# Start of the shared-expert sweep: split first load, and chunk 0's routing moved into its own gate/up trips

A Trainium2 kernel in raw Bass, reviewed for correctness before it was run.

## The reference

~~~python
import numpy as np
import jax
import jax.numpy as jnp
def _softmax(x, axis=-1):
    return jax.nn.softmax(x, axis=axis)
def _gelu(x):
    return jax.nn.gelu(x, approximate=True)
def _silu(x):
    return jax.nn.silu(x)
def _sigmoid(x):
    return jax.nn.sigmoid(x)
def _layernorm(x, axis=-1, eps=1e-05):
    m = jnp.mean(x, axis=axis, keepdims=True)
    v = jnp.var(x, axis=axis, keepdims=True)
    return (x - m) / jnp.sqrt(v + eps)
def _scatter_add(tgt, idx, src, axis=0):
    return tgt.at[idx].add(src)
def _segment_sum(src, seg, n):
    return jax.ops.segment_sum(src, seg, n)
kernel_name = 'mk_recurrent_d1_jaxref_r2_116360'
def setup_inputs(seed: int=0):
    np.random.seed(seed)
    _w = jnp.asarray
    def _L0_attn_setup():
        import jax, jax.numpy as jnp
        import numpy as np
        def log_g(x):
            return jnp.where(x >= 0, jnp.log(jax.nn.relu(x) + 0.5), -jax.nn.softplus(-x))
        def _reference_tuple_inner(x, W1, b1, W2, b2, init_h):
            B, S, _ = x.shape
            Din = init_h.shape[0]
            proj = x @ W1 + b1
            hidden, forget_gate, input_gate = jnp.split(proj, 3, axis=-1)
            diff = jax.nn.softplus(-forget_gate) - jax.nn.softplus(-input_gate)
            log_coeffs = -jax.nn.softplus(diff)
            log_val_coeffs = -jax.nn.softplus(-diff)
            log_values = log_val_coeffs + log_g(hidden)
            prev_log_hidden = jnp.broadcast_to(log_g(init_h), (B, 1, Din))
            log_values = jnp.concatenate([prev_log_hidden, log_values], axis=1)
            log_coeffs = jnp.pad(log_coeffs, ((0, 0), (1, 0), (0, 0)))
            a_star = jnp.cumsum(log_coeffs, axis=1)
            log_h = a_star + jax.lax.cumlogsumexp(log_values - a_star, axis=1)
            out_h = jnp.exp(log_h[:, -S:])
            next_hidden = out_h[:, -1:]
            next_log_hidden = log_h[:, -1:]
            out = out_h @ W2 + b2
            return (out, next_hidden, next_log_hidden)
        key = jax.random.key(seed)
        ks = jax.random.split(key, 6)
        B, S, D, Din = (4, 2048, 512, 1024)
        x = jax.random.normal(ks[0], (B, S, D), jnp.float32)
        s1 = 1.0 / np.sqrt(D)
        W1 = jax.random.normal(ks[1], (D, 3 * Din), jnp.float32) * s1
        b1 = jax.random.normal(ks[2], (3 * Din,), jnp.float32) * s1
        b1 = b1.at[Din:2 * Din].add(1.0)
        s2 = 1.0 / np.sqrt(Din)
        W2 = jax.random.normal(ks[3], (Din, D), jnp.float32) * s2
        b2 = jax.random.normal(ks[4], (D,), jnp.float32) * s2
        init_h = jax.random.normal(ks[5], (Din,), jnp.float32)
        return {'x': x, 'W1': W1, 'b1': b1, 'W2': W2, 'b2': b2, 'init_h': init_h}
    _L0_attn_in = _L0_attn_setup()
    def _L0_ffn_setup():
        import jax, jax.numpy as jnp
        import numpy as np
        H = 512
        I = 1024
        E = 32
        B, S = (4, 1024)
        def _grouped_mm(a, w, group_sizes):
            return jax.lax.ragged_dot(a, w, group_sizes)
        def _swiglu(x, gw, uw, dw):
            return jax.nn.silu(x @ gw) * (x @ uw) @ dw
        key = jax.random.key(seed)
        ks = jax.random.split(key, 8)
        scale = 0.02
        inp = {'hidden_states': jax.random.normal(ks[0], (B, S, H), dtype=jnp.float32), 'gate_w': jax.random.normal(ks[1], (H, E), dtype=jnp.float32) * scale, 'shared_gate_w': jax.random.normal(ks[2], (H, I), dtype=jnp.float32) * scale, 'shared_up_w': jax.random.normal(ks[3], (H, I), dtype=jnp.float32) * scale, 'shared_down_w': jax.random.normal(ks[4], (I, H), dtype=jnp.float32) * scale, 'routed_gate_w': jax.random.normal(ks[5], (E, H, I), dtype=jnp.float32) * scale, 'routed_up_w': jax.random.normal(ks[6], (E, H, I), dtype=jnp.float32) * scale, 'routed_down_w': jax.random.normal(ks[7], (E, I, H), dtype=jnp.float32) * scale}
        return inp
    _L0_ffn_in = _L0_ffn_setup()
    _d = {'L0_attn_x': _L0_attn_in['x'], 'L0_attn_W1': _L0_attn_in['W1'], 'L0_attn_b1': _L0_attn_in['b1'], 'L0_attn_W2': _L0_attn_in['W2'], 'L0_attn_b2': _L0_attn_in['b2'], 'L0_attn_init_h': _L0_attn_in['init_h'], 'L0_ffn_gate_w': _L0_ffn_in['gate_w'], 'L0_ffn_shared_gate_w': _L0_ffn_in['shared_gate_w'], 'L0_ffn_shared_up_w': _L0_ffn_in['shared_up_w'], 'L0_ffn_shared_down_w': _L0_ffn_in['shared_down_w'], 'L0_ffn_routed_gate_w': _L0_ffn_in['routed_gate_w'], 'L0_ffn_routed_up_w': _L0_ffn_in['routed_up_w'], 'L0_ffn_routed_down_w': _L0_ffn_in['routed_down_w']}
    _x0 = _d['L0_attn_x']
    _d['L0_attn_x'] = jax.random.normal(jax.random.fold_in(jax.random.key(seed), 1), (8, 1024, 512), dtype=_x0.dtype)
    del _x0
    return _d
def reference(L0_attn_x, L0_attn_W1, L0_attn_b1, L0_attn_W2, L0_attn_b2, L0_attn_init_h, L0_ffn_gate_w, L0_ffn_shared_gate_w, L0_ffn_shared_up_w, L0_ffn_shared_down_w, L0_ffn_routed_gate_w, L0_ffn_routed_up_w, L0_ffn_routed_down_w):
    def _L0_attn_ref(x, W1, b1, W2, b2, init_h):
        import jax, jax.numpy as jnp
        import numpy as np
        def log_g(x):
            return jnp.where(x >= 0, jnp.log(jax.nn.relu(x) + 0.5), -jax.nn.softplus(-x))
        def _reference_tuple_inner(x, W1, b1, W2, b2, init_h):
            B, S, _ = x.shape
            Din = init_h.shape[0]
            proj = x @ W1 + b1
            hidden, forget_gate, input_gate = jnp.split(proj, 3, axis=-1)
            diff = jax.nn.softplus(-forget_gate) - jax.nn.softplus(-input_gate)
            log_coeffs = -jax.nn.softplus(diff)
            log_val_coeffs = -jax.nn.softplus(-diff)
            log_values = log_val_coeffs + log_g(hidden)
            prev_log_hidden = jnp.broadcast_to(log_g(init_h), (B, 1, Din))
            log_values = jnp.concatenate([prev_log_hidden, log_values], axis=1)
            log_coeffs = jnp.pad(log_coeffs, ((0, 0), (1, 0), (0, 0)))
            a_star = jnp.cumsum(log_coeffs, axis=1)
            log_h = a_star + jax.lax.cumlogsumexp(log_values - a_star, axis=1)
            out_h = jnp.exp(log_h[:, -S:])
            next_hidden = out_h[:, -1:]
            next_log_hidden = log_h[:, -1:]
            out = out_h @ W2 + b2
            return (out, next_hidden, next_log_hidden)
        return _reference_tuple_inner(x, W1, b1, W2, b2, init_h)[0]
    def _L0_ffn_ref(hidden_states, gate_w, shared_gate_w, shared_up_w, shared_down_w, routed_gate_w, routed_up_w, routed_down_w):
        import jax, jax.numpy as jnp
        import numpy as np
        H = 512
        I = 1024
        E = 32
        B, S = (4, 1024)
        def _grouped_mm(a, w, group_sizes):
            return jax.lax.ragged_dot(a, w, group_sizes)
        def _swiglu(x, gw, uw, dw):
            return jax.nn.silu(x @ gw) * (x @ uw) @ dw
        b, s, h = hidden_states.shape
        x = hidden_states.reshape(-1, h)
        shared_out = _swiglu(x, shared_gate_w, shared_up_w, shared_down_w)
        logits = x @ gate_w
        topk_ids = jnp.argmax(logits, axis=-1)
        topk_val = jnp.max(logits, axis=-1)
        scores = jax.nn.sigmoid(topk_val)[:, None]
        xs = x * scores
        tokens_per_expert = jnp.zeros((E,), jnp.int32).at[topk_ids].add(1)
        order = jnp.argsort(topk_ids)
        sorted_x = xs[order]
        g = _grouped_mm(sorted_x, routed_gate_w, tokens_per_expert)
        u = _grouped_mm(sorted_x, routed_up_w, tokens_per_expert)
        d = _grouped_mm(jax.nn.silu(g) * u, routed_down_w, tokens_per_expert)
        inv = jnp.argsort(order)
        routed_out = d[inv]
        return (shared_out + routed_out).reshape(b, s, h)
    x = L0_attn_x
    xn = _layernorm(x, axis=-1)
    s = _L0_attn_ref(xn, L0_attn_W1, L0_attn_b1, L0_attn_W2, L0_attn_b2, L0_attn_init_h)
    g = _silu(_L0_ffn_ref(xn, L0_ffn_gate_w, L0_ffn_shared_gate_w, L0_ffn_shared_up_w, L0_ffn_shared_down_w, L0_ffn_routed_gate_w, L0_ffn_routed_up_w, L0_ffn_routed_down_w))
    x = x + s * g
    return x
_drawn_inputs = setup_inputs
def setup_inputs(seed=0):
    import zlib
    import numpy as np
    out = dict(_drawn_inputs(seed))
    spreads = {}
    factors = {'L0_attn_W1': 4.117,
     'L0_attn_b1': 8.0,
     'L0_attn_b2': 8.0,
     'L0_attn_init_h': 8.0,
     'L0_ffn_gate_w': 3.762,
     'L0_ffn_routed_gate_w': 3.751,
     'L0_ffn_routed_up_w': 3.713,
     'L0_ffn_routed_down_w': 3.707,
     'L0_ffn_shared_gate_w': 3.348,
     'L0_ffn_shared_up_w': 3.277,
     'L0_ffn_shared_down_w': 3.277}
    for name, (base, spread) in spreads.items():
        noise = np.random.default_rng([zlib.crc32(name.encode()), seed]).standard_normal(out[name].shape)
        drawn = base * np.exp(spread * noise) if base else spread * noise
        out[name] = jnp.asarray(drawn.astype(out[name].dtype))
    for name, factor in factors.items():
        out[name] = (out[name] * factor).astype(out[name].dtype)
    return out
~~~

## The kernel before

This version passed the check below.

Parts that the change does not touch are left out, as marked.

~~~python
from contextlib import ExitStack
import concourse.bass as bass
from concourse import mybir
ALU = mybir.AluOpType
ACT = mybir.ActivationFunctionType
F32 = mybir.dt.float32
F32R = mybir.dt.float32r
BF16 = mybir.dt.bfloat16
I32 = mybir.dt.int32
U32 = mybir.dt.uint32
AX_X = mybir.AxisListType.X
P = 128
CHUNK = 512
TILES = CHUNK // P
EPS = 1e-5
UNIT = 32
PIECE = 384
SIZES = (8, 10, 12)
class Shapes:
    def __init__(self, x, W1, gate_w, sgw):
        self.B, self.S, self.D = x.shape
        self.T = self.B * self.S
# ... lines 23 to 33 left out
class Kit:
# ... lines 35 to 41 left out
    def sb(self, name, shape, dt=F32):
        return self.ctx.enter_context(self.nc.sbuf_tensor(name, shape, dt))
    def ps(self, name, shape, dt=F32):
        return self.ctx.enter_context(self.nc.psum_tensor(name, shape, dt))
    def sem(self, name):
        self.sems.append(self.nc.alloc_semaphore(name))
# ... lines 48 to 50 left out
def matmul_pairs(pe, out, w, x, start, stop):
    pe.matmul(out, w[0], x[0], start=start, stop=False)
    pe.matmul(out, w[0], x[1], start=False, stop=False)
    return pe.matmul(out, w[1], x[0], start=False, stop=stop)
def round_hi(act, hi, raw, done):
    act.activation(hi, raw, ACT.Copy).then_inc(done, 1)
def leave_lo(eng, lo, raw, hi, done):
    eng.tensor_tensor(lo, raw, hi, ALU.subtract).then_inc(done, 1)
def at_least(eng, sem, value):
    if not isinstance(value, int) or value > 0:
        eng.wait_ge(sem, value)
FIRST_PIECE, FIRST_UNIT, FIRST_THIRD, FULL, LAST = range(5)
def shared_sweep(nc, z, x, gate_w, sgw, suw, sdw, xT, xT_dram, xs_dram, ss_dram, onehot, ident, tok_dram,
                 slot, token, plan, b1, b1s, init_h, i0):
    NT, T = z.NT, z.T
    N = NT * z.E
    KD, NI, E, D, I, NCH = z.KD, z.NI, z.E, z.D, z.I, z.NCH
# ... lines 68 to 70 left out
    with ExitStack() as ctx:
# ... lines 72 to 75 left out
        QC = I // TILES
# ... lines 77 to 112 left out
        TB = CHUNK // E
        pieces = [(t, min(t + TB, NT)) for t in range(0, NT, TB)]
        assert len(pieces) <= 4 and N <= TILES * D
        flat = lambda a: a.rearrange("p q d -> p (q d)")[:, 0:N]
        tot = flat(x_in[:, 0]).rearrange("p (e t) -> p e t", e=E)
        incl = flat(x_in[:, 1]).rearrange("p (e t) -> p e t", e=E)
        base = flat(xn[:]).rearrange("p (e t) -> p e t", e=E)
        cand = flat(x_in[:, 0]).rearrange("p (t e) -> p t e", e=E)
        before = k.sb("before", [P, P], BF16)
        ones = k.sb("ones", [P, P], BF16)
        count = k.sb("count", [P, E])
        count_i = k.sb("count_i", [P, E], I32)
        full_i = k.sb("full_i", [P, E], I32)
        last_i = k.sb("last_i", [P, E], I32)
        amount = k.sb("amount", [P, 3, E])
        before_next = k.sb("before_next", [P, 3, E])
        off = k.sb("off", [P, E])
        slot_f = k.sb("slot_f", [P, NT])
        fill = k.sb("fill", [P, P], I32)
        eps = k.sb("eps", [P, 1])
        h = k.sb("h_act", [P, 2, CHUNK])
        by_expert = h[0:2 * E, 0]
        hT = k.sb("hT", [P, 2, NI, CHUNK], F32R)
        psG = [k.ps(f"psG{i}", [P, CHUNK]) for i in range(2)]
        psU = [k.ps(f"psU{i}", [P, CHUNK]) for i in range(2)]
        psY = [k.ps(f"psY{i}", [P, D]) for i in range(2)]
        psT = k.ps("psT", [P, KD, P])
        psL = k.ps("psL", [2 * E, CHUNK])
        by_token = psT[:].rearrange("p k t -> p (k t)")[:, 0:TILES * 2 * E].rearrange("p (q e) -> p q e", q=TILES)
        def turned(c, q):
            if isinstance(c, int) and c == 0 and q > 0:
                return (psG[0], psG[1], psU[0])[q - 1][:].rearrange("p (k t) -> p k t", k=KD)
            return psT[:]
        x_loaded = [k.sem(f"x_loaded{j}") for j in range(2)]
        xs_stored = k.sem("xs_stored")
        xT_stored = [k.sem(f"xT_stored{j}") for j in range(2)]
        y_stored = [k.sem(f"y_stored{j}") for j in range(2)]
        stats_done = k.sem("stats_done")
        mv_done = k.sem("mv_done")
        std_done = k.sem("std_done")
        r0_done = k.sem("r0_done")
        newton = k.sem("newton")
        xn_done = k.sem("xn_done")
        xpose_done = k.sem("xpose_done")
        xhi_done = k.sem("xhi_done")
        xlo_done = k.sem("xlo_done")
        logits_mm = k.sem("logits_mm")
        by_expert_done = k.sem("by_expert_done")
        by_token_done = k.sem("by_token_done")
        logits_done = k.sem("logits_done")
        top_done = k.sem("top_done")
        topi_done = k.sem("topi_done")
        topf_done = k.sem("topf_done")
        onehot_done = k.sem("onehot_done")
        score_done = k.sem("score_done")
# ... lines 168 to 189 left out
        def chunks(eng, one):
# ... lines 191 to 197 left out
            for j in range(2):
                one(it * 2 + j, j, it, j == 0, False)
        def nxt(c, j, it):
            return c + 1, 1 - j, it + j
        def nxt2(c, j, it):
# ... lines 203 to 211 left out
        def _(sp):
            def load(c, j, it):
                at_least(sp, xs_stored, (c - 1) * 16)
                sp.dma_start(x_in[:, j], x_v[c]).then_inc(x_loaded[j], 16)
            def store_xT(c, j, it):
                sp.wait_ge(xlo_done, (c + 1) * TILES)
                sp.dma_start(xT_dram[c], xT[j][:].bitcast(F32)).then_inc(xT_stored[j], 16)
            def store_xs(c, j, it):
                sp.wait_ge(xs_done, (c + 1) * TILES)
                sp.dma_start(xs_v[c], x_in[:, j]).then_inc(xs_stored, 16)
            def one(c, j, it, more, more2):
                if more2 and not (isinstance(c, int) and c == 0):
                    load(*nxt2(c, j, it))
                if more:
                    store_xT(*nxt(c, j, it))
                for q in range(TILES):
                    if q == TILES // 2 and more:
                        store_xs(*nxt(c, j, it))
                    sp.wait_ge(y_copied, c * TILES + q + 1)
                    sp.dma_start(ss_t[c * TILES + q][:, 0:D], y[:, q % 2]).then_inc(y_stored[q % 2], 16)
            load(0, 0, 0)
            for n, key in enumerate(order):
                at_least(sp, w_lo, n - 1)
                sp.dma_start(parts[key][2], parts[key][1]).then_inc(w_loaded[key], 16)
                if n == 1:
                    load(1, 1, 0)
                elif key == (1, TILES - 1):
                    store_xT(0, 0, 0)
                    store_xs(0, 0, 0)
                    if NCH > 2:
                        load(2, 0, 1)
            sp.wait_ge(sort_const, 4)
            for s0, s1 in ((0, P), (P, z.ROWS)):
                sp.dma_start(tok_dram[s0 * P:s1 * P].rearrange("(s p) a -> s (p a)", p=P),
                             fill[0:s1 - s0]).then_inc(filled, 16)
            sp.dma_start(b1s[:], b1.rearrange("(g p) -> p g", p=P),
# ... lines 248 to 258 left out
        def _(pool):
            pool.iota(iota_e[:], [[1, E]], base=0, channel_multiplier=0,
                      allow_small_or_imprecise_dtypes=True).then_inc(const_done, 1)
            pool.memset(eps[:], EPS).then_inc(const_done, 1)
            pool.memset(ident[:], 0.0).then_inc(const_done, 1)
            pool.wait_ge(const_done, 3)
            pool.affine_select(out=ident[:], in_=ident[:], compare_op=ALU.not_equal, fill=1.0, base=0,
                               pattern=[[-1, P]], channel_multiplier=1).then_inc(const_done, 1)
            def prep(c, j, it):
                pool.wait_ge(r0_done, c + 1)
                settle(pool, settled)
                pool.tensor_scalar(vr[:], mv[:, j, :, 1], EPS, None, ALU.add).then_inc(newton, 1)
                pool.wait_ge(newton, c * 5 + 1)
                pool.tensor_tensor(vrr[:], vr[:], r0[:], ALU.mult).then_inc(newton, 1)
# ... lines 273 to 281 left out
            def scale(c, j, it):
# ... lines 283 to 289 left out
                for q in range(TILES):
                    pool.tensor_scalar(x_in[:, j, q], x_in[:, j, q], mv[:, j, q, 0:1], rs[:, q:q + 1],
                                       ALU.subtract, ALU.mult).then_inc(xs_done, 1)
            def one(c, j, it, more, more2):
                if more2:
                    prep(*nxt2(c, j, it))
# ... lines 296 to 309 left out
        def _(act):
            act.wait_ge(const_done, 4)
            def hi(key):
                act.wait_ge(w_loaded[key], 16)
                round_hi(act, parts[key][0][0], parts[key][2], w_hi)
            def roots(c, j, it):
                act.wait_ge(mv_done, (c + 1) * TILES)
                at_least(act, r0_done, c)
                act.activation(std[:], mv[:, j, :, 1], ACT.Sqrt, bias=eps[:, 0:1]).then_inc(std_done, 1)
            def x_hi(c, j, it, q):
                act.wait_ge(xpose_done, c * TILES + q + 1)
                if q == 0:
                    at_least(act, xT_stored[j], it * 16)
                    at_least(act, u_mm, (c - 1) * NI)
                act.activation(xT[j][:, 0, :, q * P:(q + 1) * P], turned(c, q), ACT.Copy).then_inc(xhi_done, 1)
            def scores(c, j, it):
                act.wait_ge(top_done, (c + 1) * TILES)
                at_least(act, rs_done, c)
                act.activation(score[:], top[:, :, 0], ACT.Sigmoid).then_inc(score_done, 1)
            def h_hi(c, b):
                act.wait_ge(h_done, c * NI + b + 1)
                if b == 0:
                    at_least(act, y_mm, c * TILES)
                act.activation(hT[:, 0, b], h[:, b % 2], ACT.Copy).then_inc(hhi_done, 1)
            def one(c, j, it, more, more2):
                for b in range(NI):
                    act.wait_ge(g_mm, c * NI + b + 1)
                    at_least(act, hhi_done, c * NI + b - 1)
                    at_least(act, hlo_done, c * NI + b - 1)
                    act.activation(h[:, b % 2], psG[b % 2][:], ACT.Silu).then_inc(sg_done, 1)
                    if b >= 1:
                        h_hi(c, b - 1)
                    if more and b % 2 == 0:
                        x_hi(*nxt(c, j, it), b // 2)
                    weights(c, b, hi)
                h_hi(c, NI - 1)
                if more2:
                    roots(*nxt2(c, j, it))
                for q in range(TILES):
                    act.wait_ge(y_mm, c * TILES + q + 1)
                    at_least(act, y_stored[q % 2], (c * (TILES // 2) + q // 2) * 16)
                    act.activation(y[:, q % 2], psY[q % 2][:], ACT.Copy).then_inc(y_copied, 1)
                    if more and q == 0:
                        scores(*nxt(c, j, it))
            roots(0, 0, 0)
            hi("router")
            for q in range(TILES):
                x_hi(0, 0, 0, q)
            hi((0, 0))
            hi((1, 0))
            roots(1, 1, 0)
            scores(0, 0, 0)
            chunks(act, one)
        @block.vector
        def _(dve):
            dve.wait_ge(const_done, 4)
            def lo(key):
                dve.wait_ge(w_hi, order.index(key) + 1)
                (hi_part, lo_part), _, raw_part = parts[key]
                leave_lo(dve, lo_part, raw_part, hi_part, w_lo)
            def stats_of(c, j, it, q):
                if q == 0:
                    dve.wait_ge(x_loaded[j], (it + 1) * 16)
                    at_least(dve, mv_done, c * TILES)
                dve.bn_stats(stats[:, q], x_in[:, j, q]).then_inc(stats_done, 1)
            def moments(c, j, it):
                dve.wait_ge(stats_done, (c + 1) * TILES)
                at_least(dve, xs_done, (c - 1) * TILES)
                at_least(dve, xn_done, (c - 1) * TILES)
                settle(dve, settled)
                for q in range(TILES):
                    dve.bn_aggr(mv[:, j, q], stats[:, q]).then_inc(mv_done, 1)
            def normalise(c, j, it):
                dve.wait_ge(std_done, c + 1)
                at_least(dve, newton, c * 5)
                dve.reciprocal(r0[:], std[:]).then_inc(r0_done, 1)
                dve.wait_ge(newton, c * 5 + 5)
                at_least(dve, xpose_done, c * TILES)
                for q in range(TILES):
                    dve.tensor_scalar(xn[:, q], x_in[:, j, q], mv[:, j, q, 0:1], rstd[:, j, q:q + 1],
                                      ALU.subtract, ALU.mult).then_inc(xn_done, 1)
            def x_lo(c, j, it, q):
                dve.wait_ge(xhi_done, c * TILES + q + 1)
                sl = slice(q * P, (q + 1) * P)
                dve.tensor_tensor(xT[j][:, 1, :, sl], turned(c, q), xT[j][:, 0, :, sl], ALU.subtract)\
                    .then_inc(xlo_done, 1)
            def experts_out(c, j, it):
                dve.wait_ge(logits_mm, c + 1)
                at_least(dve, hhi_done, c * NI - 1)
                at_least(dve, hlo_done, c * NI - 1)
                dve.tensor_copy(by_expert, psL[:]).then_inc(by_expert_done, 1)
            def route(c, j, it):
                dve.wait_ge(by_token_done, c + 1)
                at_least(dve, topi_done, c * TILES)
                dve.tensor_reduce(logits[:], by_token.rearrange("p q (h e) -> p q e h", h=2), AX_X, ALU.add)\
                    .then_inc(logits_done, 1)
                dve.wait_ge(logits_done, c + 1)
                at_least(dve, score_done, c)
                settle(dve, settled)
                for q in range(TILES):
                    dve.max(top[:, q], logits[:, q]).then_inc(top_done, 1)
                dve.wait_ge(top_done, (c + 1) * TILES)
                at_least(dve, topf_done, c)
                settle(dve, settled)
                for q in range(TILES):
                    dve.max_index(topi[:, q], top[:, q], logits[:, q]).then_inc(topi_done, 1)
# ... lines 416 to 419 left out
                for q in range(TILES):
                    dve.tensor_scalar(onehot[:, bass.ds(c * TILES + q, 1), :].rearrange("p a e -> p (a e)"),
                                      iota_e[:], topf[:, q:q + 1], None, ALU.is_equal).then_inc(onehot_done, 1)
            def h_mul(c, b):
                dve.wait_ge(sg_done, c * NI + b + 1)
# ... lines 425 to 439 left out
            def sort(b):
# ... lines 441 to 481 left out
                elif b == 6:
                    for e in range(E):
                        ins = dve.tensor_scalar(base[:, e, :], base[:, e, :], off[:, e:e + 1], None, ALU.add)
                    link(ins)
                elif b == 7:
                    for n, (t0, t1) in enumerate(pieces):
                        dve.wait_ge(piece_mm, len(pieces) + n + 1)
                        dve.tensor_tensor(cand[:, t0:t1], psY[n % 2][:, 0:(t1 - t0) * E].rearrange("p (t e) -> p t e", e=E),
                                          base[:, :, t0:t1].rearrange("p e t -> p t e"), ALU.add).then_inc(piece_read, 1)
                    dve.wait_ge(piece_read, 2 * len(pieces))
            def slots():
                link(dve.tensor_tensor(cand, cand, onehot[:], ALU.mult))
                link(dve.tensor_reduce(slot_f[:], cand, AX_X, ALU.add))
                link(dve.tensor_copy(slot[:], slot_f[:]))
            def one(c, j, it, more, more2):
                for b in range(NI):
                    if not more:
                        sort(b)
                    h_mul(c, b)
                    if b >= 1:
                        h_lo(c, b - 1)
                    if more and b % 2 == 0:
                        x_lo(*nxt(c, j, it), b // 2)
                    weights(c, b, lo)
                    if more2 and b >= NI - TILES:
                        stats_of(*nxt2(c, j, it), b - NI + TILES)
                h_lo(c, NI - 1)
                if more2:
                    moments(*nxt2(c, j, it))
                if more:
                    experts_out(*nxt(c, j, it))
                if more2:
                    normalise(*nxt2(c, j, it))
                if more:
                    route(*nxt(c, j, it))
                if not more:
                    slots()
            def start(c):
                for q in range(TILES):
                    stats_of(c, c, 0, q)
                moments(c, c, 0)
            start(0)
            normalise(0, 0, 0)
            lo("router")
            for q in range(TILES):
                x_lo(0, 0, 0, q)
            experts_out(0, 0, 0)
            lo((0, 0))
            lo((1, 0))
            start(1)
            route(0, 0, 0)
            normalise(1, 1, 0)
            chunks(dve, one)
        @block.tensor
        def _(pe):
            pe.wait_ge(const_done, 4)
            def transposes(c, j, it, q):
                pe.wait_ge(xn_done, c * TILES + q + 1)
                if not (isinstance(c, int) and c == 0):
                    pe.wait_ge(xlo_done, c * TILES + q)
                    if q == 0:
                        pe.wait_ge(logits_done, c)
                for kb in range(KD):
                    mm = pe.transpose(turned(c, q)[:, kb, :], xn[:, q, kb * P:(kb + 1) * P], ident[:])
                mm.then_inc(xpose_done, 1)
            def router(c, j, it):
                pe.wait_ge(xlo_done, (c + 1) * TILES)
                at_least(pe, by_expert_done, c)
                for kb in range(KD):
                    for a in range(2):
                        mm = pe.matmul(psL[:], rt[:, kb].rearrange("p h e -> p (h e)"), xT[j][:, a, kb, :],
                                       start=(kb == 0 and a == 0), stop=(kb == KD - 1 and a == 1))
                mm.then_inc(logits_mm, 1)
            def turn_logits(c, j, it):
                pe.wait_ge(by_expert_done, c + 1)
                settle(pe, settled)
                for q in range(TILES):
                    mm = pe.transpose(by_token[:, q, :], by_expert[:, q * P:(q + 1) * P], ident[0:2 * E, 0:2 * E])
                mm.then_inc(by_token_done, 1)
            def sort(b):
                cols = onehot[:].rearrange("p t e -> p (t e)")
                for w, b0, n0 in ((ones, 0, 0), (before, 5, len(pieces))):
                    here = range(2 * (b - b0), min(2 * (b - b0) + 2, len(pieces))) if b0 <= b < b0 + 2 else ()
                    for n in here:
                        t0, t1 = pieces[n]
                        if n0 + n == 0:
                            pe.wait_ge(sort_const, 5)
                            pe.wait_ge(onehot_done, NT)
                            pe.wait_ge(y_copied, (NCH - 1) * TILES)
                        at_least(pe, piece_read, n0 + n - 1)
                        pe.matmul(psY[n % 2][:, 0:(t1 - t0) * E], w[:], cols[:, t0 * E:t1 * E],
                                  start=True, stop=True).then_inc(piece_mm, 1)
            def one(c, j, it, more, more2):
                first = isinstance(c, int) and c == 0
                for b in range(NI):
                    cols = slice(b * P, (b + 1) * P)
                    for m, bank, done, freed in ((0, psG[b % 2], g_mm, sg_done), (1, psU[b % 2], u_mm, h_done)):
                        if first and b % 2 == 0:
                            pe.wait_ge(w_lo, order.index((m, b // 2)) + 1)
                        at_least(pe, freed, c * NI + b - 1)
                        for kb in range(KD):
                            mm = matmul_pairs(pe, bank[:], (gup[0][:, m, kb, cols], gup[1][:, m, kb, cols]),
                                              (xT[j][:, 0, kb, :], xT[j][:, 1, kb, :]), kb == 0, kb == KD - 1)
                        mm.then_inc(done, 1)
                    if more and b % 2 == 0:
                        transposes(*nxt(c, j, it), b // 2)
                    if not more:
                        sort(b)
                if more:
                    router(*nxt(c, j, it))
                if not more:
                    pe.wait_ge(piece_read, 2 * len(pieces))
                for q in range(TILES):
                    sl = slice(q * P, (q + 1) * P)
                    at_least(pe, y_copied, c * TILES + q - 1)
                    for kb in range(NI):
                        if q == 0:
                            pe.wait_ge(hlo_done, c * NI + kb + 1)
                            if first and kb % 2 == 0:
                                pe.wait_ge(w_lo, order.index(("down", kb // 2)) + 1)
                        mm = matmul_pairs(pe, psY[q % 2][:], (hT[:, 0, kb, sl], hT[:, 1, kb, sl]),
                                          (dnp[0][:, kb, :], dnp[1][:, kb, :]), kb == 0, kb == NI - 1)
                    mm.then_inc(y_mm, 1)
                    if more and q == 0:
                        turn_logits(*nxt(c, j, it))
            for q in range(TILES):
                transposes(0, 0, 0, q)
            pe.wait_ge(w_lo, 1)
            router(0, 0, 0)
            turn_logits(0, 0, 0)
            chunks(pe, one)
def recurrence_sweep(nc, z, xT, xT_dram, W1, b1s, W2, b2, i0, ss_dram, slot, token, tok_dram, plan,
                     orders, listed):
    KD, NB, D, B, NCH = z.KD, z.NB, z.D, z.B, z.NCH
    CPS = z.S // CHUNK
    assert CPS == 2 and B >= 2
    UPS = CPS * NB
    ss_t = ss_dram.rearrange("(t p) d -> t p d", p=P)
    GI, GF, GH = 2, 1, 0
    SIGMOID_SET, TINY = "sigmoid_and_others", 1e-30
    with ExitStack() as ctx:
        k = Kit(nc, ctx)
        w1 = [k.sb(f"w1_{h}", [P, KD, 3 * z.DIN], F32R) for h in ("hi", "lo")]
        w2 = [k.sb(f"w2_{h}", [P, NB, D], F32R) for h in ("hi", "lo")]
        w1v = W1.rearrange("(k p) n -> p k n", p=P)
        w2v = W2.rearrange("(k p) n -> p k n", p=P)
        def w1_part(w, kb):
            return w.rearrange("p k (g n) -> p k g n", g=3)[:, :, :, kb * P:(kb + 1) * P]
        bh5 = k.sb("bh5", [P, NB])
        b2all = k.sb("b2all", [P, D])
# ... lines 632 to 682 left out
        w1_hi, w1_lo, w2_hi, w2_lo = (k.sem(n) for n in ("w1_hi", "w1_lo", "w2_hi", "w2_lo"))
        def bias(g, kb):
            return b1s[:, g * NB + kb:g * NB + kb + 1]
        def bank(n, g):
# ... lines 687 to 693 left out
        def _(sp):
            def load_weights(kb):
# ... lines 696 to 699 left out
                sp.dma_start(raw2[j], w2v[:, kb, :]).then_inc(w2_loaded[j], 16)
            def load(c, j):
                sp.wait_ge(h_mm, (c - 1) * NB)
                sp.dma_start(xT[j][:].bitcast(F32), xT_dram[c - CPS]).then_inc(xT_loaded[j], 16)
# ... lines 704 to 729 left out
        def _(pool):
# ... lines 731 to 734 left out
            def tail(U, kb):
                pool.wait_ge(scan_done, U + 1)
                settle(pool, settled)
                pool.tensor_copy(state[:, kb:kb + 1], hs[:, CHUNK - 1:CHUNK]).then_inc(state_done, 1)
            def body(u0, seq, first):
                for n in range(UPS):
                    U, kb = u0 + n, n % NB
                    if first:
                        for t in range(n * z.NT // UPS, (n + 1) * z.NT // UPS):
                            pool.indirect_dma_start(
                                out=tok_dram, out_offset=bass.IndirectOffsetOnAxis(ap=slot[:, t:t + 1], axis=0),
                                in_=token[:, t:t + 1], in_offset=None).then_inc(table_written, 16)
                    tail(U, kb)
            sequences(pool, body)
        @block.scalar
        def _(act):
# ... lines 751 to 753 left out
            def split(U):
                act.wait_ge(scan_done, U + 1)
                act.wait_ge(out_mm, U)
                act.activation(hT[:, 0, :], hs[:], ACT.Copy).then_inc(hi_done, 1)
            def hi(kb):
                j, n = kb % 2, kb // 2 + 1
                act.wait_ge(w1_loaded[j], n * 16 * KD)
# ... lines 761 to 764 left out
            hi(1)
            def body(u0, seq, first):
                act.preload_act_table_set(SIGMOID_SET)
                for n in range(UPS):
                    U, kb = u0 + n, n % NB
                    act.wait_ge(f_mm, U + 1)
                    act.wait_ge(df_done, U)
                    act.activation(lf[:], bank(n, 0)[:], ACT.Sigmoid, bias=bias(GF, kb)).then_inc(sf_done, 1)
                    if not (first and n == 0):
                        split(U - 1)
                    act.wait_ge(i_mm, U + 1)
                    act.activation(li[:], bank(n, 1)[:], ACT.Sigmoid, bias=bias(GI, kb)).then_inc(si_done, 1)
                    act.wait_ge(sf_done, U + 1)
                    act.activation(lf[:], lf[:], ACT.Ln, bias=tiny[:, 0:1]).then_inc(lnf_done, 1)
                    act.wait_ge(si_done, U + 1)
                    act.activation(li[:], li[:], ACT.Ln, bias=tiny[:, 0:1]).then_inc(lni_done, 1)
                    act.wait_ge(h_mm, U + 1)
                    act.wait_ge(bg_done, U)
                    act.activation(gh[:], bank(n, 2)[:], ACT.Sigmoid, bias=bias(GH, kb)).then_inc(sh_done, 1)
                    act.wait_ge(df_done, U + 1)
                    act.wait_ge(scan_done, U)
# ... lines 786 to 792 left out
        def _(dve):
            dve.tensor_scalar(bh5[:], b1s[:, GH * NB:(GH + 1) * NB], 0.5, None, ALU.add).then_inc(consts, 1)
            dve.wait_ge(init_done, 1)
            dve.scalar_tensor_tensor(start[:], i0[:], 0.5, i1[:], ALU.add, ALU.max).then_inc(consts, 1)
# ... lines 797 to 812 left out
            def output(c):
                for q in range(TILES):
# ... lines 815 to 819 left out
                    dve.tensor_tensor(y[:, q], psY[q][:], b2all[:], ALU.add).then_inc(y_done, 1)
            def lo(kb):
                j = kb % 2
                dve.wait_ge(w1_hi, kb + 1)
# ... lines 824 to 853 left out
            begin_list()
            def body(u0, seq, first):
                for n in range(UPS):
                    U, kb = u0 + n, n % NB
# ... lines 858 to 890 left out
        def _(pe):
# ... lines 892 to 895 left out
            def outputs(U, n, c):
# ... lines 897 to 907 left out
                for q in range(TILES):
                    mm = pe.matmul(psY[q][:], hT[:, 1, q * P:(q + 1) * P], w2[0][:, kb, :],
                                   start=False, stop=kb == NB - 1)
                    if kb == NB - 1 and q < TILES - 1:
                        mm.then_inc(y_mm, 1)
                mm.then_inc(out_mm, 1)
            def gate_mm(n, g, third, j, done):
                kb = n % NB
                cols = slice(third * z.DIN + kb * P, third * z.DIN + (kb + 1) * P)
                for kk in range(KD):
                    mm = matmul_pairs(pe, bank(n, g)[:], (w1[0][:, kk, cols], w1[1][:, kk, cols]),
                                      (xT[j][:, 0, kk, :], xT[j][:, 1, kk, :]), kk == 0, kk == KD - 1)
                mm.then_inc(done, 1)
            def body(u0, seq, first):
                for n in range(UPS):
                    U, kb, j = u0 + n, n % NB, n // NB
# ... lines 924 to 938 left out
def routed_sweep(nc, z, x, rgw, ruw, rdw, xs_dram, ss_dram, tok_dram, orders, listed, ident, out):
    KD, NI, D, E, T, NU = z.KD, z.NI, z.D, z.E, z.T, z.NU
    GROUPS = PIECE // P
    STEP = P // UNIT
    SR = NU // STEP
    NQ = NI // 2
    KH = NI // 2
    MOST = z.MOST
    LEAST, MOST_UNITS = SIZES[0], SIZES[-1]
    D0, D1 = NQ, NQ + 1
    PARTS = NQ + 2
    RING = 3
    WIDE = (GROUPS - 1) * STEP + 1
# ... lines 952 to 954 left out
    with ExitStack() as ctx:
# ... lines 956 to 1081 left out
        def _(pool):
            def fetch(dst, src, at, done):
                pool.indirect_dma_start(out=dst, out_offset=None, in_=src,
                                        in_offset=bass.IndirectOffsetOnAxis(ap=at, axis=0)).then_inc(done, 16)
            def index(at, g, rows=P):
                return at[0:rows, g * STEP:g * STEP + 1]
            pool.wait_ge(table, 4)
# ... lines 1089 to 1094 left out
            for g in range(GROUPS):
                pool.wait_ge(out_stored[g], 16)
            def gathers(p, u, nxt):
                for g in range(GROUPS):
                    pool.wait_ge(xg_loaded[g], (p + 1) * 16)
                settle(pool, settled)
                pool.tensor_copy(at_x[:], gather_at[:, bass.ds(nxt, WIDE)]).then_inc(at_x_done, 1)
                pool.wait_ge(at_x_done, p + 2)
                pool.wait_ge(turned_x, (p + 1) * GROUPS)
# ... lines 1104 to 1119 left out
            def scatter(p, g, rows):
                pool.wait_ge(yo_done[g], p + 1)
                settle(pool, settled)
                pool.indirect_dma_start(
                    out=out_rows, out_offset=bass.IndirectOffsetOnAxis(ap=index(at_out, g, rows), axis=0),
                    in_=yo[g][0:rows], in_offset=None, bounds_check=T - 1, oob_is_err=False).then_inc(out_stored[g], 16)
            def scatters(p, n):
                for g in range(2):
# ... lines 1128 to 1137 left out
            def expert(e):
# ... lines 1139 to 1143 left out
                SIZE = MOST_UNITS
# ... lines 1145 to 1175 left out
        def _(act):
            act.sem_inc(sg_done, 2)
            def x_hi(p, g):
                act.wait_ge(turned_x, p * GROUPS + g + 1)
                act.activation(xT[:, 0, :, turned(g)], psX[:], ACT.Copy).then_inc(xhi, 1)
# ... lines 1181 to 1185 left out
            def piece(p, e, n, split):
# ... lines 1187 to 1190 left out
                def h_hi(b):
# ... lines 1192 to 1197 left out
                    act.activation(hT[:, 0, b], h[b % 2][:], ACT.Copy).then_inc(hhi, 1)
                def hi(q):
                    if split:
                        if q < D0:
# ... lines 1202 to 1231 left out
        def _(dve):
            dve.sem_inc(h_done, 2)
            for g in range(GROUPS):
                dve.sem_inc(z_done[g], 1)
            def x_lo(p, g):
                dve.wait_ge(xhi, p * GROUPS + g + 1)
                dve.tensor_tensor(xT[:, 1, :, turned(g)], psX[:], xT[:, 0, :, turned(g)], ALU.subtract).then_inc(xlo, 1)
# ... lines 1239 to 1245 left out
            dve.tensor_copy(by_step[0], numbers).then_inc(table, 1)
            dve.tensor_scalar(clipped, psY[0][:, 0:NU], float(T - 1), None, ALU.min).then_inc(table, 1)
            dve.memset(gather_at[:, NU:NU + 16], 0)
            dve.memset(scatter_at[:, NU:NU + 16], T).then_inc(table, 1)
# ... lines 1250 to 1256 left out
            def piece(p, e, n, split):
# ... lines 1258 to 1261 left out
                def h_lo(b):
                    dve.wait_ge(hhi, p * NI + b + 1)
                    dve.tensor_tensor(hT[:, 1, b], h[b % 2][:], hT[:, 0, b], ALU.subtract).then_inc(hlo, 1)
                def lo(q):
                    if split:
                        split_lo(dve, q, e + 1)
# ... lines 1268 to 1305 left out
        def _(pe):
# ... lines 1307 to 1309 left out
            def turn_x(p, g):
                pe.wait_ge(xg_loaded[g], (p + 1) * 16)
                at_least(pe, xlo, p * GROUPS + g)
                for kb in range(KD):
                    mm = pe.transpose(psX[:, kb, :], xg[g][:, kb * P:(kb + 1) * P], ident[:])
                mm.then_inc(turned_x, 1)
            def passed_x(p, g):
                pe.wait_ge(xlo, p * GROUPS + g)
                pe.sem_inc(turned_x, 1)
            pe.wait_ge(back_done, 1)
            for n in range(STEP):
                mm = pe.transpose(psY[0][:, n * SR:(n + 1) * SR], back[:, n * P:(n + 1) * P], ident[0:SR, 0:SR])
            mm.then_inc(turned_table, 1)
            pe.wait_ge(table, 2)
            for g in range(GROUPS):
                turn_x(0, g)
            pe.wait_ge(cleared, 4)
            def up_part(p, e, n):
                N = n * UNIT
                def up(b, m, bank, done):
                    q, cols = b // 2, slice(b % 2 * P, b % 2 * P + P)
                    for kb in range(KD):
                        mm = matmul_pairs(pe, bank[b % 2][:, 0:N],
                                          [pair(w[q][:])[:, m, kb, cols] for w in (whi, wlo)],
                                          [xT[:, a, kb, 0:N] for a in range(2)], kb == 0, kb == KD - 1)
                    mm.then_inc(done, 1)
                for b in range(NI):
                    if b % 2 == 0:
# ... lines 1338 to 1375 left out
def moe_recurrent_kernel(nc, x, W1, b1, W2, b2, init_h, gate_w, sgw, suw, sdw, rgw, ruw, rdw, out):
    z = Shapes(x, W1, gate_w, sgw)
    xT_dram = nc.dram_tensor("xT_dram", [z.NCH, P, 2, z.KD, CHUNK], F32).ap()
    xs_dram = nc.dram_tensor("xs_dram", [z.T, z.D], F32).ap()
    ss_dram = nc.dram_tensor("ss_dram", [z.T, 2 * z.D], F32).ap()
    tok_dram = nc.dram_tensor("tok_dram", [z.ROWS * P, 1], I32).ap()
    with ExitStack() as ctx:
# ... lines 1383 to 1392 left out
        xT = [transposed.enter_context(nc.sbuf_tensor(f"xT{j}", [P, 2, z.KD, CHUNK], F32R)) for j in range(2)]
        with nc.sbuf_tensor("onehot", [P, z.NT, z.E], BF16) as onehot:
# ... lines 1395 to 1400 left out
_INS = ["L0_attn_x", "L0_attn_W1", "L0_attn_b1", "L0_attn_W2", "L0_attn_b2", "L0_attn_init_h",
        "L0_ffn_gate_w", "L0_ffn_shared_gate_w", "L0_ffn_shared_up_w", "L0_ffn_shared_down_w",
        "L0_ffn_routed_gate_w", "L0_ffn_routed_up_w", "L0_ffn_routed_down_w"]
def kernel(**inputs):
# ... lines 1405 to 1409 left out
    for name in _INS:
        a = np.ascontiguousarray(inputs[name])
        arrays[f"in_{name}"] = a
        args.append(nc.dram_tensor(f"in_{name}", a.shape, mybir.dt.from_np(a.dtype), kind="ExternalInput").ap())
    args.append(nc.dram_tensor("out_0", inputs["L0_attn_x"].shape, F32, kind="ExternalOutput").ap())
# ... lines 1415 to 1418 left out
~~~

## The change

The change shortens the time before the first gate/up matmul of the shared sweep. Chunk 0 of x is loaded as four tiles on separate semaphores so that statistics start on the first tile, and a small Sqrt brings in its activation table early. Chunk 0's router, logit turn, routing, scores and chunk 1's normalisation move from the prologue into trips 0 to 3 of chunk 0, and chunk 1's transposes move to trips 2, 3, 5 and 6. The expert-major logits of chunk 0 are kept in the still unused tail of `onehot`, because `h` is busy during those trips.

~~~diff
--- before.py
+++ after.py
@@ -130,9 +130,8 @@
         slot_f = k.sb("slot_f", [P, NT])
         fill = k.sb("fill", [P, P], I32)
         eps = k.sb("eps", [P, 1])
         h = k.sb("h_act", [P, 2, CHUNK])
-        by_expert = h[0:2 * E, 0]
         hT = k.sb("hT", [P, 2, NI, CHUNK], F32R)
         psG = [k.ps(f"psG{i}", [P, CHUNK]) for i in range(2)]
         psU = [k.ps(f"psU{i}", [P, CHUNK]) for i in range(2)]
         psY = [k.ps(f"psY{i}", [P, D]) for i in range(2)]
@@ -142,14 +141,23 @@
         def turned(c, q):
             if isinstance(c, int) and c == 0 and q > 0:
                 return (psG[0], psG[1], psU[0])[q - 1][:].rearrange("p (k t) -> p k t", k=KD)
             return psT[:]
+        def by_expert(c):
+            if isinstance(c, int) and c == 0:
+                return onehot[0:2 * E].rearrange("p t e -> p (t e)")[:, N - 2 * CHUNK:N].bitcast(F32)
+            return h[0:2 * E, 0]
+        def turned_after(c, b):
+            after = (2, 3, 5, 6) if isinstance(c, int) and c == 0 else (0, 2, 4, 6)
+            return after.index(b) if b in after else None
+        x0_loaded = [k.sem(f"x0_loaded{q}") for q in range(TILES - 1)]
         x_loaded = [k.sem(f"x_loaded{j}") for j in range(2)]
         xs_stored = k.sem("xs_stored")
         xT_stored = [k.sem(f"xT_stored{j}") for j in range(2)]
         y_stored = [k.sem(f"y_stored{j}") for j in range(2)]
         stats_done = k.sem("stats_done")
         mv_done = k.sem("mv_done")
+        std_first = k.sem("std_first")
         std_done = k.sem("std_done")
         r0_done = k.sem("r0_done")
         newton = k.sem("newton")
         xn_done = k.sem("xn_done")
@@ -228,9 +236,10 @@
                     if q == TILES // 2 and more:
                         store_xs(*nxt(c, j, it))
                     sp.wait_ge(y_copied, c * TILES + q + 1)
                     sp.dma_start(ss_t[c * TILES + q][:, 0:D], y[:, q % 2]).then_inc(y_stored[q % 2], 16)
-            load(0, 0, 0)
+            for q in range(TILES):
+                sp.dma_start(x_in[:, 0, q], x_v[0][:, q]).then_inc((x0_loaded + x_loaded[0:1])[q], 16)
             for n, key in enumerate(order):
                 at_least(sp, w_lo, n - 1)
                 sp.dma_start(parts[key][2], parts[key][1]).then_inc(w_loaded[key], 16)
                 if n == 1:
@@ -338,11 +347,13 @@
                     at_least(act, hlo_done, c * NI + b - 1)
                     act.activation(h[:, b % 2], psG[b % 2][:], ACT.Silu).then_inc(sg_done, 1)
                     if b >= 1:
                         h_hi(c, b - 1)
-                    if more and b % 2 == 0:
-                        x_hi(*nxt(c, j, it), b // 2)
+                    if more and turned_after(c, b) is not None:
+                        x_hi(*nxt(c, j, it), turned_after(c, b))
                     weights(c, b, hi)
+                    if b == 3 and isinstance(c, int) and c == 0:
+                        scores(c, j, it)
                 h_hi(c, NI - 1)
                 if more2:
                     roots(*nxt2(c, j, it))
                 for q in range(TILES):
@@ -350,16 +361,17 @@
                     at_least(act, y_stored[q % 2], (c * (TILES // 2) + q // 2) * 16)
                     act.activation(y[:, q % 2], psY[q % 2][:], ACT.Copy).then_inc(y_copied, 1)
                     if more and q == 0:
                         scores(*nxt(c, j, it))
+            act.activation(std[:, 0:1], eps[:], ACT.Sqrt, bias=eps[:, 0:1]).then_inc(std_first, 1)
+            act.wait_ge(std_first, 1)
             roots(0, 0, 0)
             hi("router")
+            hi((0, 0))
             for q in range(TILES):
                 x_hi(0, 0, 0, q)
-            hi((0, 0))
             hi((1, 0))
             roots(1, 1, 0)
-            scores(0, 0, 0)
             chunks(act, one)
         @block.vector
         def _(dve):
             dve.wait_ge(const_done, 4)
@@ -367,10 +379,13 @@
                 dve.wait_ge(w_hi, order.index(key) + 1)
                 (hi_part, lo_part), _, raw_part = parts[key]
                 leave_lo(dve, lo_part, raw_part, hi_part, w_lo)
             def stats_of(c, j, it, q):
+                if isinstance(c, int) and c == 0:
+                    dve.wait_ge((x0_loaded + x_loaded[0:1])[q], 16)
+                elif q == 0:
+                    dve.wait_ge(x_loaded[j], (it + 1) * 16)
                 if q == 0:
-                    dve.wait_ge(x_loaded[j], (it + 1) * 16)
                     at_least(dve, mv_done, c * TILES)
                 dve.bn_stats(stats[:, q], x_in[:, j, q]).then_inc(stats_done, 1)
             def moments(c, j, it):
                 dve.wait_ge(stats_done, (c + 1) * TILES)
@@ -396,9 +411,9 @@
             def experts_out(c, j, it):
                 dve.wait_ge(logits_mm, c + 1)
                 at_least(dve, hhi_done, c * NI - 1)
                 at_least(dve, hlo_done, c * NI - 1)
-                dve.tensor_copy(by_expert, psL[:]).then_inc(by_expert_done, 1)
+                dve.tensor_copy(by_expert(c), psL[:]).then_inc(by_expert_done, 1)
             def route(c, j, it):
                 dve.wait_ge(by_token_done, c + 1)
                 at_least(dve, topi_done, c * TILES)
                 dve.tensor_reduce(logits[:], by_token.rearrange("p q (h e) -> p q e h", h=2), AX_X, ALU.add)\
@@ -499,11 +514,18 @@
                         sort(b)
                     h_mul(c, b)
                     if b >= 1:
                         h_lo(c, b - 1)
-                    if more and b % 2 == 0:
-                        x_lo(*nxt(c, j, it), b // 2)
+                    if b == 2 and isinstance(c, int) and c == 0:
+                        route(c, j, it)
+                    if more and turned_after(c, b) is not None:
+                        x_lo(*nxt(c, j, it), turned_after(c, b))
                     weights(c, b, lo)
+                    if isinstance(c, int) and c == 0:
+                        if b == 0:
+                            experts_out(c, j, it)
+                        elif b == 1:
+                            normalise(*nxt(c, j, it))
                     if more2 and b >= NI - TILES:
                         stats_of(*nxt2(c, j, it), b - NI + TILES)
                 h_lo(c, NI - 1)
                 if more2:
@@ -522,16 +544,13 @@
                 moments(c, c, 0)
             start(0)
             normalise(0, 0, 0)
             lo("router")
+            lo((0, 0))
             for q in range(TILES):
                 x_lo(0, 0, 0, q)
-            experts_out(0, 0, 0)
-            lo((0, 0))
             lo((1, 0))
             start(1)
-            route(0, 0, 0)
-            normalise(1, 1, 0)
             chunks(dve, one)
         @block.tensor
         def _(pe):
             pe.wait_ge(const_done, 4)
@@ -555,9 +574,9 @@
             def turn_logits(c, j, it):
                 pe.wait_ge(by_expert_done, c + 1)
                 settle(pe, settled)
                 for q in range(TILES):
-                    mm = pe.transpose(by_token[:, q, :], by_expert[:, q * P:(q + 1) * P], ident[0:2 * E, 0:2 * E])
+                    mm = pe.transpose(by_token[:, q, :], by_expert(c)[:, q * P:(q + 1) * P], ident[0:2 * E, 0:2 * E])
                 mm.then_inc(by_token_done, 1)
             def sort(b):
                 cols = onehot[:].rearrange("p t e -> p (t e)")
                 for w, b0, n0 in ((ones, 0, 0), (before, 5, len(pieces))):
@@ -582,10 +601,14 @@
                         for kb in range(KD):
                             mm = matmul_pairs(pe, bank[:], (gup[0][:, m, kb, cols], gup[1][:, m, kb, cols]),
                                               (xT[j][:, 0, kb, :], xT[j][:, 1, kb, :]), kb == 0, kb == KD - 1)
                         mm.then_inc(done, 1)
-                    if more and b % 2 == 0:
-                        transposes(*nxt(c, j, it), b // 2)
+                    if first and b == 0:
+                        router(c, j, it)
+                    if first and b == 1:
+                        turn_logits(c, j, it)
+                    if more and turned_after(c, b) is not None:
+                        transposes(*nxt(c, j, it), turned_after(c, b))
                     if not more:
                         sort(b)
                 if more:
                     router(*nxt(c, j, it))
@@ -605,11 +628,9 @@
                     if more and q == 0:
                         turn_logits(*nxt(c, j, it))
             for q in range(TILES):
                 transposes(0, 0, 0, q)
-            pe.wait_ge(w_lo, 1)
-            router(0, 0, 0)
-            turn_logits(0, 0, 0)
+            pe.wait_ge(xlo_done, TILES)
             chunks(pe, one)
 def recurrence_sweep(nc, z, xT, xT_dram, W1, b1s, W2, b2, i0, ss_dram, slot, token, tok_dram, plan,
                      orders, listed):
     KD, NB, D, B, NCH = z.KD, z.NB, z.D, z.B, z.NCH
~~~

## The check

The check is the build for the chip, then a run in the instruction-level simulator with its race detector on. The run must end, and the outputs must be finite and agree with the reference within bounds. The ways it can end:

A. it passes
B. a data race: two accesses to the same memory (SBUF, PSUM or DRAM) that nothing orders, a PSUM bank conflict among them
C. a semaphore race: a wait that different increments can meet, or an increment or clear that is not ordered with a wait and can change what the wait sees
D. deadlock or hang: instructions wait on each other for ever, whether the build finds the cycle, the simulator stops, or the run times out
E. NaN or inf turns up in an output or on the way
F. wrong values: finite, but they differ from the reference by more than the check allows
G. a read of memory that was never written or still holds another tile's data, or an access out of bounds
H. the build refuses the kernel: no space, an operand or instruction that the hardware rules do not allow, or a check of the builder such as low-precision accumulation
I. the chip stops the program with an error

## The review, before the run

Sizes: NT=64, E=32, N=2048, NI=8, KD=4, TILES=4, NCH=16.

**Split load.** Tiles 0 to 2 signal `x0_loaded`, and tile 3 signals `x_loaded[0]`. DVE waits for each at 16 before its `bn_stats`. `x_loaded[0]` still holds 16 after chunk 0, so chunk 2's wait for 32 is right. `load(2)` waits for `xs_stored`, so no other increment can meet the first wait. Pool and SP touch `x_in[:, 0]` only downstream of all four DVE waits.

**Scratch in `onehot`.** Columns 1024:2048 of bf16 are 2048 bytes, or 512 fp32 on 64 partitions, which matches `psL`. They cover tiles 32 to 63. Chunk 0 writes tiles 0 to 3, and tile 32 is first written in chunk 8. DVE has waited for `by_token_done` long before that, so PE's read is over. Every scratch byte is overwritten before the sort reads `onehot`. The size-changing `.bitcast(F32)` is the one builder question, since the visible precedent keeps the element size.

**PSUM.** The prologue borrows psG[0], psG[1] and psU[0] for transposes. `pe.wait_ge(xlo_done, TILES)` replaces the wait that `router` used to supply, so the gate/up matmuls cannot overwrite unread data. `turn_logits(0)` writes psT after that same wait. `transposes(1, q=0)` then waits for `logits_done` 1, after DVE's reduce of `by_token`. psL has its own bank, and `router(1)` waits for `by_expert_done` 1.

**Router weights.** The direct `w_lo` 1 wait is gone, but trip 0 waits for `w_lo` 2 and 3 before `router`. ACT and DVE both moved (0,0) ahead of the x split, so the order of `w_hi` and `w_lo` is kept.

**Chain through chunk 0.**
- PE trip 0 runs `router`. DVE trip 0 runs `experts_out`. PE trip 1 runs `turn_logits` after its u matmul, so DVE's `h_mul(0, 1)` is not blocked.
- DVE trip 0 splits its weights before trip 1's `normalise(1)`, so PE trip 2 gets `w_lo` 5.
- PE trip 2 finishes its matmuls before it waits for `xn_done` 5 and `logits_done` 1. DVE trip 2 runs `route(0)` before `x_lo(1, 0)`, which supplies the second.
- Transposes q=1, 2, 3 at trips 3, 5, 6 need `xlo_done` 5, 6, 7, from DVE trips 2, 3, 5. ACT uses the same mapping.
- ACT trip 3 runs `scores(0)` after `top_done` 4. Pool can then scale, SP stores and issues `load(2)`, and DVE's `stats_of(2, 0)` at trip 4 is released. SP reaches that point after `w_lo` 9. DVE supplies it by trip 3.

**Least trust.** `normalise(1)` now precedes `route(0)` on DVE. It waits for `newton` 10, from Pool's `prep(1)`. If Pool's hidden prologue ran `scale(0)` before `prep(1)`, Pool would wait for a score that needs `route(0)`, and the kernel would deadlock. The old DVE order would have allowed that. The visible evidence is against it: Pool's `one` starts with `prep(*nxt2(...))`, steady-state DVE runs normalise before route, and ACT's prologue had `roots(1, 1, 0)` before `scores(0, 0, 0)`.

A second doubt is `weights(0, 3, hi)`, which precedes `scores(0)`. A down key there whose load SP issues after `store_xs(0)` would also deadlock. That would take nine keys after the prologue's three in four trips, whereas PE's waits up to trip 4 ask for only five.

**Other reuse.** `std_first` orders the dummy write to `std` before `roots(0)`. `xn` is rewritten after `xpose_done` 4, and `r0` after `newton` 5. xT[0] is rewritten after `u_mm` 8, which follows `router(0)` on PE. `by_expert(1)` returns to `h` with the old waits. `turned_after` equals the old even-trip rule for every chunk but 0.

**Numerics.** The operations and their operands are the same and only their order changes. `sqrt(2 * EPS)` is finite and is overwritten.

Chances: A 75, B 4, C 1, D 11, E 1, F 2, G 1, H 5, I 0.

Forecast: A

## The result

The version passed the check. It also gave the right result on a Trainium2 chip.

## An earlier try

An earlier version of this change deadlocked:

~~~text
DeadlockException: Deadlock detected!
simulate(): machine quiescent with 47 timeline(s) still parked — deadlock:
  core 0 I-1151: parked on SemWait { wait: SyncWait { sync_type: semaphore, id: 118, ant_name: Some("xhi_done"), wait_mode: sem_ge_imm, wait_value: Some(5), wait_reg: None }, receive_overhead_ns: 7 }
  core 0 I-1153: parked on DeviceAcquire { device: Engine { engine: DVE, component: WAIT_STAGE }, role: OTHER, parts: DeviceParts { mask: 65535, mode: 0 } }
  core 0 I-1155: parked on DeviceAcquire { device: Engine { engine: DVE, component: WAIT_STAGE }, role: OTHER, parts: DeviceParts { mask: 65535, mode: 0 } }
  core 0 I-1157: parked on DeviceAcquire { device: Engine { engine: DVE, component: WAIT_STAGE }, role: OTHER, parts: DeviceParts { mask: 65535, mode: 0 } }
  core 0 I-1159: parked on DeviceAcquire { device: Engine { engine: DVE, component: WAIT_STAGE }, role: OTHER, parts: DeviceParts { mask: 65535, mode: 0 } }
  core 0 I-2058: parked on DeviceAcquire { device: Engine { engine: PE, component: WAIT_STAGE }, role: OTHER, parts: DeviceParts { mask: 65535, mode: 0 } }
[cut]
~~~

From that version to this one:

~~~diff
--- before.py
+++ after.py
@@ -509,28 +509,28 @@
                 link(dve.tensor_reduce(slot_f[:], cand, AX_X, ALU.add))
                 link(dve.tensor_copy(slot[:], slot_f[:]))
             def one(c, j, it, more, more2):
                 for b in range(NI):
                     if not more:
                         sort(b)
                     h_mul(c, b)
                     if b >= 1:
                         h_lo(c, b - 1)
+                    if b == 2 and isinstance(c, int) and c == 0:
+                        route(c, j, it)
                     if more and turned_after(c, b) is not None:
                         x_lo(*nxt(c, j, it), turned_after(c, b))
                     weights(c, b, lo)
                     if isinstance(c, int) and c == 0:
                         if b == 0:
                             experts_out(c, j, it)
                         elif b == 1:
                             normalise(*nxt(c, j, it))
-                        elif b == 2:
-                            route(c, j, it)
                     if more2 and b >= NI - TILES:
                         stats_of(*nxt2(c, j, it), b - NI + TILES)
                 h_lo(c, NI - 1)
                 if more2:
                     moments(*nxt2(c, j, it))
                 if more:
                     experts_out(*nxt(c, j, it))
                 if more2:
                     normalise(*nxt2(c, j, it))
~~~

## Which parts matter

Each of these was run through the same check:

- the change without its part at lines 342 to 361 (from `if more and b % 2 == 0:`) of the kernel before: deadlocked ("DeadlockException: Deadlock detected! / simulate(): machine quiescent with 14 timeline(s) still parked — deadlock: /   core 0 I-1119: parked on SemWait { wait: SyncWait { sync_type: semaphore, id: 156, ant_name: Some("sg_done"), wait_mode: sem_ge_imm, wait_value: Some(1), wait_reg: None }, receive_overhead_ns: 11 }")

## Why

The change moves chunk 0's routing out of the prologue into the trips of chunk 0, so semaphores now tie engines together inside those trips. The two runs that failed both broke this ordering.

**`route(0)` before `x_lo(1, 0)` on DVE.** `turned_after` is 0 at b=2, so PE runs `transposes(1, …, 0)` after its trip-2 matmuls. There it waits on `pe.wait_ge(logits_done, c)` with c=1.
- In the earlier try, DVE's trip 2 had `x_lo(1, 0)` first and `route(0)` after `weights`. `x_lo` waits for `xhi_done` 1·4+0+1 = 5.
- That increment is ACT's `x_hi(1, 0)`, which waits for `xpose_done` 5 from PE's transposes. Those wait for `logits_done` 1 from the `route(0)` standing behind the waiting DVE instruction.
- The report shows exactly `xhi_done`, `wait_value: Some(5)`, with further DVE instructions queued behind it. Moving the call above `x_lo` is the whole difference to the passing version.

**`scores(0)` in ACT's trip 3.** It waits for `top_done` 4, which `route(0)` in DVE's trip 2 supplies.
- The left-out part restores ACT's old text, with `scores(0, 0, 0)` in the prologue before `chunks(act, one)`.
- DVE's first wait in trip 0 is `h_mul(0, 0)`, on `sg_done` 1. The Silu that gives it stands after `scores(0)` on ACT, and the `route(0)` that frees `scores(0)` stands two trips later on DVE.
- The report names `sg_done` with value 1. PE's trip 2 has a wait of that value too, but PE cannot pass `turn_logits(0)` in trip 1 without `by_expert_done` 1 from DVE's trip 0. So the waiter is DVE.

**Transposed x in borrowed banks.** `psG[0]`, `psG[1]` and `psU[0]` hold chunk 0's tiles 1 to 3. DVE now runs `lo((0, 0))` before its `x_lo` calls, so `w_lo` 2 no longer implies that they are finished. `pe.wait_ge(xlo_done, TILES)` does. Without it, PE's first matmul could read unfinished `xT[0]` and overwrite `psG[0]` (not run).

**Expert-major logits of chunk 0.** `h[:, 0]` holds trip 0's Silu result, and for c=0 the waits on `hhi_done` and `hlo_done` in `experts_out` have value −1 and vanish. Left in `h`, the copy could overwrite data that `h_hi` and `h_lo` still read (not run). The new place is columns 1024 to 2047 of `onehot`, that is tiles 32 to 63, first written by chunk 8's routing. DVE waits for `by_token_done` 1 in `route(0)`, after PE's read.

**Normalisation of chunk 1.** It stands in DVE's trip 1, so `xn_done` 5 exists before `x_lo(1, 0)` in trip 2. Placed after that `x_lo`, it would close the same kind of cycle as the earlier try (not run).

**Split load.** Three tiles have their own semaphores, and the fourth keeps `x_loaded[0]` at 16. Chunk 2's wait for 32 therefore still counts right.

**Not settled.** The left-out run removes all ACT edits together: the trip mapping, the weight order, the early Sqrt and the moved scores. It stops before it could say whether the others are needed. Pool's prologue, `order` and `weights` stand in lines left out; the pass shows only that they fit. No run shows the time gained or the margin of the numerics.

## On a chip

The version also gave the right result on a Trainium2 chip. The check's race detector counts a PSUM bank conflict as a race. On the chip, two engines meeting in the same bank and 32-partition quadrant end, by the Trainium skill's "PSUM — Partial Sum Buffer" page, in an error status and often wrong data. Here the code orders the reuse with `pe.wait_ge(xlo_done, TILES)` and `logits_done`; how many chip runs were made is not shown.

## The review in hindsight

The forecast was right. The deciding step was following each wait in PE's trip 2 back to its producer: "DVE trip 2 runs `route(0)` before `x_lo(1, 0)`, which supplies the second." The earlier try had those two the other way round and deadlocked on `xhi_done` 5, so this was the line that mattered.

The second step was "ACT trip 3 runs `scores(0)` after `top_done` 4." The run without the ACT edits shows what happens with `scores(0)` in the prologue: DVE stops at `sg_done` 1.

The review also saw that `pe.wait_ge(xlo_done, TILES)` replaces an order that `router` used to supply.

Its two named doubts, Pool's prologue order and a down key in `weights(0, 3, hi)`, depended on lines left out. The pass closes both. Its doubt about the size-changing `.bitcast(F32)` was also closed, since the build accepted it.

One small gap: it did not say why chunk 0's logits could no longer sit in `h`, where the c=0 waits in `experts_out` have value −1 and vanish. No conclusion rested on that.

## What to carry to other kernels

When work moves from a prologue into loop trips, list for each engine the order of its waits and increments within each trip, and follow every wait to the trip that supplies it. The order of two calls within one trip can decide: here the consumer's wait ahead of `route(0)` closed a cycle through DVE, ACT and PE. Move together those engines' parts of such a step whose waits would otherwise close a cycle; a call left in one engine's prologue can wait for work that another engine now does only after that prologue's engine has gone on.
